# A change to a kernel

A Trainium2 kernel in Tile. Each change is traced through the code before it is run; then its result is given, and at the end why.

## The inputs

The reference program's inputs, by name, type and shape:

~~~text
x: float32 [16, 256, 256]
itok_B_0_6: int32 [16]
L0_cond_down_w: float32 [8, 256, 128]
L0_cond_down_b: float32 [8, 128]
L0_cond_up_w: float32 [8, 128, 256]
L0_cond_up_b: float32 [8, 256]
L0_cond_ln_g: float32 [8, 256]
L0_cond_ln_b: float32 [8, 256]
L0_ffn_gate_w: float32 [256, 8]
L0_ffn_gate_b: float32 [8]
L0_ffn_sh_w1: float32 [256, 1024]
L0_ffn_sh_b1: float32 [1024]
L0_ffn_sh_w2: float32 [1024, 256]
L0_ffn_sh_b2: float32 [256]
L0_ffn_ew1: float32 [8, 256, 1024]
L0_ffn_eb1: float32 [8, 1024]
L0_ffn_ew2: float32 [8, 1024, 256]
L0_ffn_eb2: float32 [8, 256]
~~~

## The kernel

This version passes the check below. Parts that the changes do not touch are left out, as marked.

~~~python
from contextlib import ExitStack, nullcontext
import concourse.bass as bass
import concourse.tile as tile
from concourse import mybir
from concourse.bass import ds
from concourse.masks import make_identity
from concourse._compat import with_exitstack
F32 = mybir.dt.float32
F16 = mybir.dt.float16
I32 = mybir.dt.int32
AF = mybir.ActivationFunctionType
ALU = mybir.AluOpType
AX = mybir.AxisListType
PSUM = bass.MemoryType.PSUM
DRAM = bass.MemoryType.DRAM
P = 128
NB = 16
S = 256
D = 256
FF = 1024
E = 8
NT = NB * S
NTILE = NT // P
NC = FF // P
KC = D // P
BLK = 256
NSTAT = 2
NFULL = 32 - NSTAT * E
STREAM = (0, (NFULL + 2) // 3, (NFULL + 2) // 3 + (NFULL + 1) // 3)
NHALF = 24
SURE = 5
TOP_AT = 18
# ... lines 33 to 39 stand in the diff
TG = 1024
P0_AT = 3
RATIO = 1.2
N_ACT = 10
N_TAB = 3
TINY = 75
N_AHEAD = 16
ALT = (3, 5, 7)
# ... lines 48 to 50 left out
POOLED = tuple(range(0, NB, 2))
# ... lines 52 to 56 left out
WCOLS = O_W2 + 2 * NC * D
TAILF = 11 + D
EXP_MASK = 0x7F800000
S_BITS = float((127 + 14 + 127) << 23)
R_BITS = float(14 << 23)
ROOT_S_BITS = float(204 << 23)
ROOT_R_BITS = float(50 << 23)
LN_EPS = 1e-5
RSQRT_SEED = float(0x5F3759DF)
@with_exitstack
def adapter_moe_kernel(
    ctx: ExitStack,
    tc: tile.TileContext,
    x: bass.AP,
    xT: bass.AP,
    ids: bass.AP,
    adp: bass.AP,
    rows: bass.AP,
    lngb: bass.AP,
    gate_w: bass.AP,
    gate_b: bass.AP,
    ew: bass.AP,
    eb2: bass.AP,
    sb2: bass.AP,
    out: bass.AP,
):
    nc = tc.nc
    keep = ctx.enter_context(tc.tile_pool(name="keep", bufs=1))
    hp = ctx.enter_context(tc.tile_pool(name="hp", bufs=2))
    dp = ctx.enter_context(tc.tile_pool(name="dp", bufs=1, space=DRAM))
    ps_a = ctx.enter_context(tc.tile_pool(name="ps_a", bufs=3, space=PSUM))
    ps_y = ctx.enter_context(tc.tile_pool(name="ps_y", bufs=1, space=PSUM))
    early = ctx.enter_context(ExitStack())
# ... lines 90 to 98 stand in the diff
    xlnT = const([P, NB, 2, KC, S], F16, "xlnT")
    wsh = const([P, WCOLS], F16, "wsh")
    tsh = const([P, 11], F32, "tsh")
    L = const([P, NTILE, E], F32, "L")
    oh = const([P, 2, NTILE, E], F32, "oh")
    m1 = const([P, NTILE], F32, "m1")
    sli = const([P, 2, NTILE], I32, "sli")
    tst = [const([P, TAILF], F32, f"tst{i}") for i in range(NBUF)]
    ident = const([P, P], F16, "ident")
    make_identity(nc, ident)
    def pow2_scales(m, s_bits, r_bits):
        n = m.shape[1]
        e = hp.tile([P, n], I32, tag=f"p2e{n}", name=f"p2e{n}")
        nc.vector.tensor_scalar(m, m, 1e-18, None, ALU.max)
        nc.vector.tensor_scalar(e, m.bitcast(I32), EXP_MASK, None, ALU.bitwise_and)
        nc.vector.tensor_scalar(s_bits.bitcast(I32), e, -1.0, S_BITS, ALU.mult, ALU.add)
        nc.vector.tensor_scalar(r_bits.bitcast(I32), e, R_BITS, None, ALU.subtract)
    def pow2_root_ops(v, s_bits, r_bits):
        n = v.shape[1]
        e = hp.tile([P, n], I32, tag=f"p2e{n}", name=f"p2e{n}")
        V = nc.vector
        return (
            lambda: V.tensor_scalar(v, v, 1e-36, None, ALU.max),
            lambda: V.tensor_scalar(
                e, v.bitcast(I32), 24, 23, ALU.logical_shift_right, ALU.logical_shift_left
            ),
            lambda: V.tensor_scalar(
                s_bits.bitcast(I32), e, -1.0, ROOT_S_BITS, ALU.mult, ALU.add
            ),
            lambda: V.tensor_scalar(r_bits.bitcast(I32), e, ROOT_R_BITS, None, ALU.add),
        )
    def pow2_root_scales(v, s_bits, r_bits):
        for f in pow2_root_ops(v, s_bits, r_bits):
            f()
    def allmax(dst, src):
        nc.gpsimd.partition_all_reduce(dst, src, P, bass.bass_isa.ReduceOp.max)
# ... lines 135 to 141 stand in the diff
    hbound = const([P, 1], F32, "hbound")
    mx = const([P, 2], F32, "mx")
    sx = const([P, 2], F32, "sx")
    rx = const([P, 2], F32, "rx")
    rlog = const([P, 1], F32, "rlog")
    gw = const([P, 2, KC, E], F16, "gw")
    def x_scales():
        nc.vector.tensor_reduce(amx0[:, 0:1], gb_t[:, 0:16], AX.X, ALU.max, apply_absolute_value=True)
        nc.vector.tensor_reduce(amx0[:, 1:2], gb_t[:, 16:32], AX.X, ALU.max, apply_absolute_value=True)
        nc.vector.tensor_reduce(amx0[:, 2:3], gw32, AX.XY, ALU.max, apply_absolute_value=True)
        allmax(amx, amx0)
        nc.vector.tensor_tensor(hbound, amx[:, 0:1], amx[:, 1:2], ALU.add)
        nc.vector.scalar_tensor_tensor(
            hbound, hbound, 2.0 * 256.0 * 256.0, hbound, ALU.mult, ALU.mult
        )
        nc.vector.tensor_scalar(mx[:, 0:1], amx[:, 0:1], 16.0, amx[:, 1:2], ALU.mult, ALU.add)
        nc.vector.tensor_copy(mx[:, 1:2], amx[:, 2:3])
        pow2_scales(mx, sx, rx)
        nc.vector.tensor_tensor(rlog, rx[:, 0:1], rx[:, 1:2], ALU.mult)
        nc.vector.tensor_scalar(gw[:, 0], gw32, sx[:, 1:2], None, ALU.mult)
        nc.vector.scalar_tensor_tensor(
            gw[:, 1], gw32, sx[:, 1:2], gw[:, 0], ALU.mult, ALU.subtract
        )
    pooled = []
    def anchor(ins):
        pooled[:] = [getattr(ins, "ins", ins)]
    def rsqrt(pool, r, var, n):
        V = nc.vector
        t = pool.tile([P, n], F32, tag=f"rs_t{n}", name="rs_t")
        a = pool.tile([P, n], F32, tag=f"rs_a{n}", name="rs_a")
        V.tensor_scalar(a, var, LN_EPS, None, ALU.add)
        yield
        V.tensor_scalar(
            r.bitcast(I32), a.bitcast(I32), -0.5, RSQRT_SEED, ALU.mult, ALU.add
        )
        yield
        for _ in range(3):
            V.scalar_tensor_tensor(t, r, -0.5, r, ALU.mult, ALU.mult)
            yield
            V.tensor_tensor(t, t, a, ALU.mult)
            yield
            V.scalar_tensor_tensor(r, t, 1.5, r, ALU.add, ALU.mult)
# ... lines 184 to 187 left out
    pyt = [ps_y.tile([P, 2, D], F32, tag=f"py{t}", name=f"py{t}") for t in range(2)]
# ... lines 189 to 191 left out
    def halves(w):
        return w[:, O_W1 : O_W1 + 2 * KC * FF], w[:, O_W2 : O_W2 + 2 * NC * D]
    def mlp_steps(xin, w, tail, evac, nt=2, act_hi=False, hh=None):
        n_tok = nt * P
        if hh is None:
            hh = hp.tile([P, 2, NC, BLK], F16, tag="hh", name="hh")
# ... lines 198 to 200 left out
        def g1(c):
# ... lines 202 to 215 left out
            nc.scalar.activation(
# ... lines 217 to 220 left out
                scale=tail[:, 8:9],
            )
            if c % 4 == 3:
                hi = hh[:, 0, c - 3 : c + 1, 0:n_tok]
                h4 = h32[:, :, 0:n_tok]
                if act_hi:
                    nc.scalar.activation(hi, h4, AF.Copy, scale=tail[:, 9:10])
                else:
                    nc.vector.tensor_scalar(hi, h4, tail[:, 9:10], None, ALU.mult)
                later.append(
                    lambda: nc.vector.scalar_tensor_tensor(
                        hh[:, 1, c - 3 : c + 1, 0:n_tok], h4, tail[:, 9:10], hi,
                        ALU.mult, ALU.subtract,
                    )
                )
        def g2(c):
# ... lines 237 to 240 left out
            q, t = c // 2 // nt * 2 + c % 2, c // 2 % nt
            seq = [
                (hl, wl, k)
                for k in range(q * 2, q * 2 + 2)
                for hl, wl in ((0, 0), (0, 1), (1, 0))
            ]
            for i, (hl, wl, k) in enumerate(seq):
                mm = nc.tensor.matmul(
                    py[t],
                    hh[:, hl, k, t * P : (t + 1) * P],
# ... lines 251 to 254 left out
                last_mm[:] = [getattr(mm, "ins", mm)]
            if q == 3 and c % 2:
                later.append(lambda: evac(t, py[t]))
        return g1, g2, nt
# ... lines 259 to 261 left out
    def settle(n):
        ins = None
        for f in later[:n]:
            ins = f()
            ins = getattr(ins, "ins", ins)
        del later[:n]
        return ins
    def unit_steps(unit):
        g1, g2, nt = unit
        prev, pn = pend.pop() if pend else (None, 0)
        pend.append((g2, nt))
# ... lines 273 to 284 left out
    def flush():
        g2, nt = pend.pop()
        settle(9)
        for c in range(4 * nt):
            g2(c)
        settle(9)
    def shared_unit(b, act_hi=False):
        def evac(t, py):
            dst = base[:, 2 * b + t, :]
            nc.vector.scalar_tensor_tensor(dst, py, tsh[:, 10:11], dst, ALU.mult, ALU.add)
        return mlp_steps(xlnT[:, b], halves(wsh), tsh, evac, act_hi=act_hi)
# ... lines 296 to 298 left out
    junk = [xlnT[:, NB - 2 : NB].rearrange("p b l k s -> p (b l k s)")]
    def alloc_wst(pool):
        i = len(wst)
        wst.append(pool.tile([P, WCOLS], F16, tag=f"wst{i}", name=f"wst{i}", bufs=1))
    def prep_half(e, h):
        n = 2056 - 8 * h
        if e in ALT:
            o = h * 2 * 2056
            t = xlnT.rearrange("p b l k s -> p (b l k s)")[:, o : o + 2 * n].bitcast(F32)
        else:
            t = wp.tile([P, 2056], F32, tag="wf", name="wf", bufs=2)
# ... lines 310 to 313 left out
    class Prep:
# ... lines 315 to 326 left out
        def bmax(self):
            nc.vector.tensor_reduce(
                self.m0[:, 1:2], self.wf[0][:, 2048:2056], AX.X, ALU.max,
# ... lines 330 to 333 left out
        def hscale_step(self, i):
            m = self.m
            if i == 0:
                nc.vector.scalar_tensor_tensor(
                    m[:, 1:2], m[:, 1:2], 2.0, m[:, 1:2], ALU.mult, ALU.mult
                )
            else:
                nc.vector.scalar_tensor_tensor(
                    m[:, 1:2], m[:, 0:1], hbound, m[:, 1:2], ALU.mult, ALU.add
# ... lines 343 to 350 left out
        def tail1(self, tl):
            nc.vector.tensor_copy(tl[:, 0:8], self.wf[0][:, 2048:2056])
            nc.vector.tensor_tensor(tl[:, 8:9], rx[:, 0:1], self.rc[:, 0:1], ALU.mult)
            nc.vector.tensor_copy(tl[:, 9:10], self.sc[:, 1:2])
        def tail2(self, tl):
            rc = self.rc
            ins = nc.vector.tensor_tensor(tl[:, 10:11], rc[:, 1:2], rc[:, 2:3], ALU.mult)
            return getattr(ins, "ins", ins)
# ... lines 359 to 373 left out
        def hi(self, h):
            w, o = self.weights(), (O_W1, O_W2)[h]
            n = 2048 // HIP
            for i in range(HIP):
                ins = nc.scalar.activation(
                    w[:, o + i * n : o + (i + 1) * n], self.wf[h][:, i * n : (i + 1) * n],
                    AF.Copy, scale=self.sc[:, 2 * h : 2 * h + 1],
                )
            return getattr(ins, "ins", ins)
        def lo_steps(self, h):
            w, o = self.weights(), (O_W1, O_W2)[h]
            n = 2048 // LOP
            for i in range(LOP):
                ins = nc.vector.scalar_tensor_tensor(
# ... lines 388 to 390 left out
                    ALU.mult, ALU.subtract,
                )
                yield getattr(ins, "ins", ins)
        def lo(self, h):
            return list(self.lo_steps(h))[-1]
        def split_steps(self):
            e, tail = self.e, tst[self.e % NBUF]
            nc.vector.tensor_copy(tail[:, 0:11], self.tl)
            nc.sync.dma_start(tail[:, 11 : 11 + D], eb2[e : e + 1, :].partition_broadcast(P))
# ... lines 400 to 407 left out
    def run(steps):
        for _ in steps:
# ... lines 410 to 414 left out
    def load_xT(ap, b):
        xTt = ap.tile([P, KC, S], F32, tag="xTt", name="xTt", bufs=4)
        nc.sync.dma_start(xTt, xT[b])
        return xTt
    def adapter_load(ap, b, early=None, xTt=None):
        xt = ap.tile([P, 2, D], F32, tag="xt", name="xt", bufs=6)
        nc.sync.dma_start(xt, x[b * S : (b + 1) * S, :].rearrange("(t p) d -> p t d", p=P))
        if xTt is None:
            xTt = load_xT(ap, b)
        if early is not None:
            early()
# ... lines 426 to 442 stand in the diff
                pz, wa[:, k * P : (k + 1) * P], xTt[:, k, :], start=k == 0, stop=k == KC - 1
            )
        zT = ap.tile([P, S], F32, tag="zT", name="zT")
        return zT, lambda: nc.scalar.activation(zT, pz, AF.Relu, bias=wa[:, 512:513])
    def adapter_up(loaded, zT):
        wa = loaded[2]
        py = ps_t.tile([P, 2, D], F32, tag="pt", name="pya")
        for t in range(2):
            nc.tensor.matmul(
                py[:, t, :], zT[:, t * P : (t + 1) * P], wa[:, 256:512], start=True, stop=True
            )
        return py
    def adapter_stats(ap, loads, pys):
        n = len(loads)
        st = ap.tile([P, 2 * n, 6], F32, tag=f"st{n}", name="st")
        mv = ap.tile([P, 2 * n, 2], F32, tag=f"mv{n}", name="mv")
        rstd = ap.tile([P, 2 * n], F32, tag=f"rstd{n}", name="rstd")
        for i in range(n):
            y = loads[i][0]
            nc.vector.tensor_tensor(y, pys[i], y, ALU.add)
            yield 600
            for t in range(2):
                nc.vector.bn_stats(st[:, 2 * i + t, :], y[:, t, :])
                yield 335
        for j in range(2 * n):
            nc.vector.bn_aggr(mv[:, j, :], st[:, j, :])
# ... lines 469 to 502 stand in the diff
        pt = ps_t.tile([P, 2, KC, S], F16, tag="pt", name="ptx")
        for t in range(2):
            for l in range(2):
# ... lines 506 to 512 stand in the diff
        return lambda: nc.scalar.activation(xlnT[:, b], pt, AF.Copy)
    turned = []
    def gate(b):
        pg = ps_t.tile([P, 2, E], F32, tag="pt", name="pg")
        for t in range(2):
            tok = slice(t * P, (t + 1) * P)
            seq = [(xl, wl, k) for k in range(KC) for xl, wl in ((0, 0), (0, 1), (1, 0))]
            for i, (xl, wl, k) in enumerate(seq):
                nc.tensor.matmul(
                    pg[:, t, :], xlnT[:, b, xl, k, tok], gw[:, wl, k, :],
                    start=i == 0, stop=i == len(seq) - 1,
                )
        return lambda: nc.vector.scalar_tensor_tensor(
            L[:, 2 * b : 2 * b + 2, :], pg, rlog,
            gateb_b.unsqueeze(1).broadcast_to([P, 2, E]), ALU.mult, ALU.add,
        )
    room = base[:, NTILE - 1, :].bitcast(I32)
    scratch = []
    def iota_f(n, name, base=0, step=1, cm=0, dt=F32):
        if dt is I32:
            ti = const([P, n], I32, name)
        else:
            o = sum(scratch)
            ti = room[:, o : o + n]
            scratch.append(n)
        nc.gpsimd.iota(ti, pattern=[[step, n]], base=base, channel_multiplier=cm)
        if dt is I32:
            return ti
        tf = const([P, n], dt, name)
# ... lines 542 to 551 stand in the diff
    nc.vector.memset(ones, 1.0)
    mc = const([P, len(GRPS) + 1, E], F16, "mc")
    nc.vector.memset(mc[:, 0, :], 0.0)
    def route_top(rp, g):
        V = nc.vector
        j0, GRP = G0[g], GRPS[g]
        TJ = [P, GRP, E]
        js = slice(j0, j0 + GRP)
        rev_b = rev8.unsqueeze(1).broadcast_to(TJ)
        def rt(shape, dt, name):
            return rp.tile(shape, dt, tag=name, name=name)
        def first_max(src, m, o):
            i = rt([P, GRP], F32, "imax")
            t = rt(TJ, F32, "fm")
            V.tensor_reduce(m, src, AX.X, ALU.max)
            yield
            V.tensor_tensor(t, src, m.unsqueeze(2).broadcast_to(TJ), ALU.is_ge)
            yield
            V.tensor_tensor(t, t, rev_b, ALU.mult)
            yield
            V.tensor_reduce(i, t, AX.X, ALU.max)
            yield
            V.tensor_tensor(o, rev_b, i.unsqueeze(2).broadcast_to(TJ), ALU.is_equal)
# ... lines 575 to 577 left out
        L2 = rt(TJ, F32, "L2")
        V.scalar_tensor_tensor(L2, oh[:, 0, js, :], -3.0e38, Lg, ALU.mult, ALU.add)
        yield
        m2 = rt([P, GRP], F32, "m2")
        yield from first_max(L2, m2, oh[:, 1, js, :])
        M = rt(TJ, F16, "M")
        V.tensor_tensor(M, oh[:, 0, js, :], oh[:, 1, js, :], ALU.add)
        yield
        ms = rt([P, E], F32, "ms")
        V.tensor_reduce(ms, M.rearrange("p j e -> p e j"), AX.X, ALU.add)
        yield
        V.tensor_tensor(mc[:, g + 1, :], mc[:, g, :], ms, ALU.add)
# ... lines 590 to 598 left out
    def route_slots(rp, g, M):
        V = nc.vector
        j0, GRP = G0[g], GRPS[g]
        TJ = [P, GRP, E]
        js = slice(j0, j0 + GRP)
        def rt(shape, dt, name):
            return rp.tile(shape, dt, tag=name, name=name)
        pr = ps_t.tile(TJ, F32, tag="pt", name="pr")
        nc.tensor.matmul(pr, ltri, M, start=True, stop=False)
        for j in range(GRP - 1):
            n = GRP - 1 - j
            nc.tensor.matmul(
                pr[:, j + 1 :, :], ones, M[:, j : j + 1, :].broadcast_to([P, n, E]),
                start=False, stop=False,
            )
        nc.tensor.matmul(
            pr, ones, mc[:, g : g + 1, :].broadcast_to(TJ), start=False, stop=True
        )
        slot = rt(TJ, F32, "slot")
        V.tensor_tensor(slot, pr, vbase.unsqueeze(1).broadcast_to(TJ), ALU.add)
        yield
        t2 = rt([P, 2, GRP, E], F32, "t2")
        V.tensor_tensor(
            t2, oh[:, :, js, :], slot.unsqueeze(1).broadcast_to([P, 2, GRP, E]), ALU.mult
        )
        yield
        sl = rt([P, 2, GRP], F32, "sl")
        V.tensor_reduce(sl, t2, AX.X, ALU.add)
        yield
# ... lines 628 to 643 stand in the diff
    def apart(group, ins):
        ins = getattr(ins, "ins", ins)
        tc.declare_no_dep(ins, group=group, reason="rows of the scatters differ")
        tc.add_to_no_dep_group(group, ins)
# ... lines 648 to 657 stand in the diff
    stat = const([P, 3], I32, "stat")
# ... lines 659 to 673 stand in the diff
    ident32 = const([P, P], F32, "ident32")
    nc.vector.tensor_copy(ident32, ident)
    counted = []
    def block_table(rp, ahead):
        V = nc.vector
        def rt(shape, dt, name):
            return rp.tile(shape, dt, tag=name, name=name)
        pc = ps_t.tile([P, E], F32, tag="pt", name="pc")
        mm = nc.tensor.matmul(pc, ones, mc[:, len(GRPS), :], start=True, stop=True)
        counted.append(getattr(mm, "ins", mm))
# ... lines 684 to 689 stand in the diff
        V.tensor_scalar(ni[:, 1, :], rest, 1, None, ALU.bitwise_and)
        V.tensor_tensor(ni[:, 0, :], rest, ni[:, 1, :], ALU.subtract)
        n = rt([P, 2, E], F32, "n")
        V.tensor_copy(n, ni)
        rb = rt([P, 2, E], F32, "rb")
        V.tensor_copy(rb[:, 0, :], rbase[:, 0, :])
        V.tensor_tensor(rb[:, 1, :], rbase[:, 1, :], rest, ALU.add)
        ea = rt([P, 2, E], F32, "ea")
        eb = rt([P, 2, E], F32, "eb")
        V.tensor_copy(ea, n)
        ends, dst = ea, eb
        for sh in (1, 2, 4):
            V.tensor_copy(dst[:, :, 0:sh], ends[:, :, 0:sh])
            V.tensor_tensor(dst[:, :, sh:], ends[:, :, sh:], ends[:, :, : E - sh], ALU.add)
            ends, dst = dst, ends
        odd0 = rt([P, 1], F32, "odd0")
        V.tensor_scalar(odd0, ends[:, 0, E - 1 : E], float(2 * NFULL), None, ALU.max)
        V.tensor_scalar(ends[:, 1, :], ends[:, 1, :], odd0, None, ALU.add)
        starts = rt([P, 2, E], F32, "starts")
        V.tensor_tensor(starts, ends, n, ALU.subtract)
# ... lines 710 to 742 stand in the diff
        )
        prev = rt([1, NFULL], I32, "prev")
        V.tensor_copy(prev[:, 1:], metaf[:, 0, 0 : NFULL - 1])
        for r, i in enumerate(STREAM):
            V.memset(prev[:, i : i + 1], E - 3 + r)
        V.tensor_tensor(metaf[:, 1, :], metaf[:, 0, :], prev, ALU.not_equal)
        V.tensor_scalar(metah, ei[:, POS_H:NPOS], E - 1, None, ALU.min)
        V.tensor_copy(used, ends[:, 1, E - 1 : E])
    w1t = const([P, NTILE], F32, "w1t")
    w2t = const([P, NTILE], F32, "w2t")
    def top2_weights(rp):
        V = nc.vector
        T8 = [P, NTILE, E]
        def rt(shape, name):
            return rp.tile(shape, F32, tag=name, name=name, bufs=1)
        tmp = rt(T8, "tmp")
        ex = rt(T8, "ex")
        V.tensor_tensor(tmp, L, m1.unsqueeze(2).broadcast_to(T8), ALU.subtract)
        nc.scalar.activation(ex, tmp, AF.Exp)
        rs = rt([P, NTILE], "rs")
        V.tensor_reduce(rs, ex, AX.X, ALU.add)
        V.reciprocal(rs, rs)
        pv = rt([P, 2, NTILE], "pv")
        for c in range(2):
            V.tensor_tensor(tmp, ex, oh[:, c], ALU.mult)
            V.tensor_reduce(pv[:, c, :], tmp, AX.X, ALU.add)
            V.tensor_tensor(pv[:, c, :], pv[:, c, :], rs, ALU.mult)
        den = rt([P, NTILE], "den")
        V.tensor_tensor(den, pv[:, 0, :], pv[:, 1, :], ALU.add)
        V.tensor_scalar(den, den, 1e-9, None, ALU.add)
        V.reciprocal(den, den)
        V.tensor_tensor(w1t, pv[:, 0, :], den, ALU.mult)
        V.tensor_tensor(w2t, pv[:, 1, :], den, ALU.mult)
    alloc_wst(keep)
# ... lines 777 to 784 stand in the diff
                    yield False
                yield True
        fillers = shared_steps()
        clock = {"pe": 0.0, "dve": 0.0, "tiny": 75.0}
        delayed = []
        def at(k, f):
            delayed.append([k, f])
# ... lines 792 to 796 left out
        def substep():
# ... lines 798 to 800 left out
            scatter_ids(SCAT)
# ... lines 802 to 810 left out
        def pe(ns, k=0):
            clock["pe"] += ns
            for _ in range(k):
                substep()
        def merge(*gens):
            res = [[] for _ in gens]
# ... lines 817 to 832 left out
        ld, hl, ys = {}, {}, {}
        with tc.manual_schedule(engines=ALLE | {ET.Pool}):
            nc.scalar.activation(warm, half, AF.Gelu_apprx_tanh)
            pw = ps_a.tile([P, BLK], F32, tag="pa", name="pw")
            for _ in range(N_WARM):
                nc.tensor.matmul(pw, ones, ones.unsqueeze(1).broadcast_to([P, 2, P]), start=True, stop=True)
            nc.sync.dma_start(ids_sb, ids)
            def first():
                nc.sync.dma_start(gb_t, lngb)
                nc.sync.dma_start(gw32, gate_w)
                xTs.append(load_xT(ap, 1))
            xTs = []
            ld[0] = adapter_load(ap, 0, first)
            wf = [prep_half(E, 0)]
            ld[1] = adapter_load(ap, 1, xTt=xTs[0])
            ld[2] = adapter_load(ap, 2)
# ... lines 849 to 855 stand in the diff
                f()
                return adapter_up(ld[b], z)
            def now(gen):
                return [v for v in gen if not (v is None or isinstance(v, int))]
            adapter_x(ap, ld[0])
            py = up(0)
            ps = Prep(E, wf)
# ... lines 863 to 866 left out
            def few(n):
                for _ in range(n):
# ... lines 869 to 882 left out
            hl[0] = adapter_hi(ap, 0)
            adapter_lo(0, hl[0])
            los = ps.lo_steps(0)
            next(los)
            copied = adapter_T(0, hl[0])()
            hi1 = getattr(copied, "ins", copied)
# ... lines 889 to 891 left out
        with (
            tc.manual_schedule(engines={ET.SP, ET.DVE, ET.Pool, ET.Activation}),
            tc.issue_after(hi1), tc.issue_after(turned[0]),
        ):
# ... lines 896 to 912 left out
            hl[1] = adapter_hi(ap, 1)
# ... lines 914 to 917 left out
            adapter_lo(1, hl[1])
# ... lines 919 to 927 left out
        with tc.manual_schedule(engines={ET.SP}):
            NP = NB // 2
            lev, pys, preps = [], first_py, None
            def rest(n):
                for _ in range(n):
# ... lines 933 to 947 left out
            def norm(bs, n):
                yield from rest(n)
                for i, b in enumerate(bs):
                    for j, ns in enumerate(adapter_ln(b, ys[b])):
                        yield ns
                        if i and j == 1:
                            hl[bs[0]] = adapter_hi(ap, bs[0])
                adapter_lo(bs[0], hl[bs[0]])
                yield 663
                hl[bs[1]] = adapter_hi(ap, bs[1])
                yield from rest(3)
                adapter_lo(bs[1], hl[bs[1]])
                yield 663
            def prep_calls():
                for _ in range(3):
# ... lines 963 to 965 left out
            def step(p):
# ... lines 967 to 975 left out
                if p == 1:
                    at(1, adapter_T(1, hl[1]))
# ... lines 978 to 1000 left out
                if p - 1 < NP:
                    ds_ = []
                    if p > 1:
                        for b in (2 * p - 2, 2 * p - 1):
                            ds_.append(at(1, adapter_T(b, hl[b])))
# ... lines 1006 to 1014 left out
            with tc.issue_after(last[0]), tc.issue_after(pooled[0]), tc.issue_after(hi1), tc.issue_after(turned[0]):
                for p in range(1, 4):
                    step(p)
            for p in range(4, NP + 3):
                step(p)
            while delayed:
                substep()
# ... lines 1022 to 1037 stand in the diff
        store_split(0)
        block_table(rp, ahead)
        nxt = Prep(2, prep_load(2))
        store_split(1)
        run(nxt.steps())
        store_split(2)
# ... lines 1044 to 1050 stand in the diff
        return dict(nt=2, pos=POS_F + 2 * i, ring=(E + d) % NBUF, meta=i)
    NS = NSTAT * E
    for s in range(NS):
        units.append(dict(nt=2, pos=2 * s, ring=s // NSTAT % NBUF, meta=None))
    for d in range(NFULL):
        units.append(full_unit(d))
        if d in HALF_AT:
            j = HALF_AT.index(d)
            units.append(dict(nt=1, pos=POS_H + j, ring=None, meta=j))
    NU = len(units)
    at_h = [s for s, u in enumerate(units) if u["nt"] == 1]
# ... lines 1062 to 1080 stand in the diff
        if u["nt"] == 2:
            e = nc.sync.value_load(metaf[0:1, 0, j : j + 1], min_val=0, max_val=E - 1)
            chg = nc.sync.value_load(metaf[0:1, 1, j : j + 1], min_val=0, max_val=1)
            kw = dict(cond=chg, cond_hint=False)
            u["w"], u["tail"] = halves(wst[u["ring"]]), tst[u["ring"]]
        else:
            e = nc.sync.value_load(metah[0:1, j : j + 1], min_val=0, max_val=E - 1)
            u["w"] = [
                wp.tile([P, 2056], F32, tag="wf", name="wf", bufs=2)[:, 0:2048].bitcast(F16)
                for _ in range(2)
            ]
            u["tail"] = cp.tile([P, TAILF], F32, tag="tsth", name="tsth", bufs=1)
        src = scr[ds(e, 1)].rearrange("o p f -> (o p) f")
# ... lines 1094 to 1107 stand in the diff
            ysb = cp.tile([P, D], F32, tag="ysb", name="ysb", bufs=4)
            with tc.issue_after(scaled[0]) if static else nullcontext():
                ins = nc.vector.scalar_tensor_tensor(
# ... lines 1111 to 1120 stand in the diff
            apart("ysc", ins)
# ... lines 1122 to 1128 stand in the diff
        for c in range(NC):
            g1(c)
            settle(9)
        for c in range(4):
            g2(c)
        settle(9)
    def combine_load(g):
        if g < NBUF:
# ... lines 1137 to 1147 stand in the diff
        j0 = 2 * b % (TG // P)
# ... lines 1149 to 1155 stand in the diff
                    nc.vector.scalar_tensor_tensor(
                        base[:, j, :], y, w[:, j : j + 1], base[:, j, :], ALU.mult, ALU.add
# ... lines 1158 to 1164 stand in the diff
            base[:, 2 * b : 2 * b + 2, :],
        )
    def add_x(b):
        xr = xlnT[:, 2 + b % 2].rearrange("p l k s -> p (l k s)").bitcast(F32)
        xr = xr.rearrange("p (t d) -> p t d", t=2)
        nc.sync.dma_start(xr, x[b * S : (b + 1) * S, :].rearrange("(t p) d -> p t d", p=P))
        bb = base[:, 2 * b : 2 * b + 2, :]
        nc.gpsimd.tensor_tensor(bb, bb, xr, ALU.add)
        nc.gpsimd.tensor_tensor(bb, bb, sb2_b.unsqueeze(1).broadcast_to([P, 2, D]), ALU.add)
    early.close()
    ps_c = ctx.enter_context(tc.tile_pool(name="ps_c", bufs=1, space=PSUM))
# ... lines 1176 to 1183 stand in the diff
            u["w"], u["tail"] = halves(wst[u["ring"]]), tst[u["ring"]]
# ... lines 1185 to 1192 stand in the diff
            if s < NS:
                e, r = s // NSTAT + 2, s % NSTAT
                if 2 < e < E:
                    if r == 0:
                        if e + 1 < E:
                            wf = prep_load(e + 1)
                        run(nxt.split_steps())
                        store_split(e)
                    elif e + 1 < E:
                        nxt = Prep(e + 1, wf)
                        run(nxt.scale_steps())
            if NS <= s + 2 < NU and units[s + 2]["nt"] == 2:
                block_weights(units[s + 2])
            if s in HLOAD:
                block_weights(HLOAD[s])
            if s == TOP_AT:
# ... lines 1209 to 1216 stand in the diff
            for j in range(SURE, SURE + 2):
                extra_half(j)
            with tc.If(count > 2 * NFULL + SURE + 2):
                for j in range(SURE + 2, NHALF):
                    extra_half(j)
        whole_unit()
        yl = {g: combine_load(g) for g in range(NT // TG)}
        for _ in fillers:
            pass
        for b in range(NB - 1):
            combine(b, yl[b * S // TG])
            store(b)
        combine(NB - 1, yl[NT // TG - 1])
        flush()
        store(NB - 1)
def _layout(i):
# ... lines 1233 to 1237 left out
    adp = np.concatenate([wd, a[pre + "up_w"], a[pre + "down_b"][:, :, None]], axis=2)
    rows = np.concatenate([a[pre + "up_b"], a[pre + "ln_g"], a[pre + "ln_b"]], axis=1)
    lngb = np.concatenate(
        [a[pre + "ln_g"].reshape(P, 16), a[pre + "ln_b"].reshape(P, 16)], axis=1
# ... lines 1242 to 1246 left out
    ew = np.concatenate(
        [
            w1.reshape(n, KC, P, NC, P).transpose(0, 2, 3, 1, 4).reshape(n, P, KC * FF),
            b1.reshape(n, NC, P).transpose(0, 2, 1),
            w2.reshape(n, NC, P, D).transpose(0, 2, 1, 3).reshape(n, P, NC * D),
        ],
        axis=2,
    )
    return {
        "x": x.reshape(NT, D),
        "xT": x.reshape(NB, S, KC, P).transpose(0, 3, 2, 1),
        "ids": a["itok_B_0_6"].reshape(1, NB),
        "adp": adp,
        "rows": rows,
# ... lines 1261 to 1265 left out
        "sb2": a[ffn + "sh_b2"].reshape(1, D),
    }
def kernel(**inputs):
# ... lines 1269 to 1283 left out
    args.append(nc.dram_tensor("out_0_dram", (NT, D), F32, kind="ExternalOutput").ap())
# ... lines 1285 to 1287 left out
    return r.results[0]["out_0_dram"].reshape(NB, S, D)
~~~

## The check

Each version is built for the chip and then run in the instruction-level simulator with its race detector on. The run must end, and the outputs must be finite and agree with the reference within bounds. A version can fail by a data race, a semaphore race, a deadlock, NaN or inf, wrong values, a read of memory that it has not written, or a refusal by the build. The simulator fills memory that was never written with NaN and refuses most reads of bytes that still belong to an earlier tile. Tile gives a tile its slot at its first write; tiles of one tag take their slots in the order in which the code first writes them, while other ready work may be reordered; a deadlock over slots is found when the kernel is built.

## Change 1, to the kernel above

~~~diff
--- before.py
+++ after.py
@@ -33,7 +33,11 @@
 POS_F = 2 * NSTAT * E
 POS_H = POS_F + 2 * NFULL
 NPOS = POS_H + NHALF
-NV = E * NT + (NPOS - POS_F) * P
+ESH = 6
+EBLK = 1 << ESH
+NULLB = E * EBLK
+NV = (NULLB + 1) * P
+PW = 544
 NBUF = 3
 GRPS = (4, 4, 4, 4, 4, 4, 4, 4)
 G0 = tuple(sum(GRPS[:g]) for g in range(len(GRPS) + 1))
@@ -90,9 +94,8 @@
     ps_t = early.enter_context(tc.tile_pool(name="ps_t", bufs=3, space=PSUM))
     scr = dp.tile([E, P, WCOLS], F16, tag="scr", name="scr")
     scrt = dp.tile([E, P, TAILF], F32, tag="scrt", name="scrt")
-    xrow = dp.tile([NT, 2 * D], F16, tag="xrow", name="xrow")
-    idx = dp.tile([NV, 1], I32, tag="idx", name="idx")
-    yrow = dp.tile([2 * NT + NV, D], F32, tag="yrow", name="yrow")
+    xslot = dp.tile([NV, PW], F16, tag="xslot", name="xslot")
+    yrow = dp.tile([2 * NT + (E + 1) * P, D], F32, tag="yrow", name="yrow")
     def const(shape, dt, name):
         return keep.tile(shape, dt, tag=name, name=name)
     base = const([P, NTILE, D], F32, "base")
@@ -135,7 +138,6 @@
     ids_sb = const([1, NB], I32, "ids_sb")
     gw32 = const([P, KC, E], F32, "gw32")
     gb_t = const([P, 32], F32, "gb_t")
-    sb2_b = const([P, D], F32, "sb2_b")
     gateb_b = const([P, E], F32, "gateb_b")
     amx0 = const([P, 3], F32, "amx0")
     amx = const([P, 3], F32, "amx")
@@ -426,17 +428,20 @@
         pid = nc.sync.value_load(ids_sb[0:1, b : b + 1], min_val=0, max_val=7)
         wa = ap.tile([P, 513], F32, tag="wa", name="wa", bufs=4)
         nc.sync.dma_start(wa, adp[ds(pid, 1)].rearrange("o p f -> (o p) f"))
-        rw = ap.tile([P, 3, D], F32, tag="rw", name="rw", bufs=6)
+        ub = ap.tile([P, 1, D], F32, tag="ub", name="ub", bufs=2)
+        row = rows[ds(pid, 1), :]
+        nc.sync.dma_start(ub[:, 0, :], row[:, 0:D].partition_broadcast(P))
+        rw = ap.tile([P, 2, D], F32, tag="rw", name="rw", bufs=6)
         nc.sync.dma_start(
-            rw.rearrange("p r d -> p (r d)"), rows[ds(pid, 1), :].partition_broadcast(P)
+            rw.rearrange("p r d -> p (r d)"), row[:, D : 3 * D].partition_broadcast(P)
         )
-        return xt, xTt, wa, rw
+        return xt, xTt, wa, rw, ub
     def adapter_x(ap, loaded):
-        y, xTt, wa, rw = loaded
-        anchor(nc.gpsimd.tensor_tensor(y, y, rw[:, 0:1, :].broadcast_to([P, 2, D]), ALU.add))
+        y, xTt, wa, rw, ub = loaded
+        anchor(nc.gpsimd.tensor_tensor(y, y, ub.broadcast_to([P, 2, D]), ALU.add))
         return y, xTt, wa, rw
     def adapter_z(ap, loaded):
-        y, xTt, wa, rw = loaded
+        y, xTt, wa, rw = loaded[:4]
         pz = ps_t.tile([P, S], F32, tag="pt", name="pz")
         for k in range(KC):
             nc.tensor.matmul(
@@ -469,34 +474,37 @@
             yield
         yield from rsqrt(ap, rstd, mv[:, :, 1], 2 * n)
         for i in range(n):
-            y, xTt, wa, rw = loads[i]
+            y, xTt, wa, rw = loads[i][:4]
             yield (rw, y, mv[:, 2 * i : 2 * i + 2, :], rstd[:, 2 * i : 2 * i + 2])
     def adapter_ln(b, st):
         rw, y, mv, rstd = st
         xn = base[:, 2 * b : 2 * b + 2, :]
         for t in range(2):
             nc.vector.scalar_tensor_tensor(
-                y[:, t, :], y[:, t, :], mv[:, t, 0:1], rw[:, 1, :], ALU.subtract, ALU.mult
+                y[:, t, :], y[:, t, :], mv[:, t, 0:1], rw[:, 0, :], ALU.subtract, ALU.mult
             )
             yield 396
         for t in range(2):
             nc.vector.scalar_tensor_tensor(
-                xn[:, t, :], y[:, t, :], rstd[:, t : t + 1], rw[:, 2, :], ALU.mult, ALU.add
+                xn[:, t, :], y[:, t, :], rstd[:, t : t + 1], rw[:, 1, :], ALU.mult, ALU.add
             )
             yield 396
+    pay = {}
+    def payload(ap, b):
+        g = b // 2
+        if g not in pay:
+            scatter_ids(sum(j // 4 <= g - 3 for _, j in todo))
+            pay[g] = ap.tile([P, 4, PW], F16, tag="pay", name="pay", bufs=3)
+        return pay[g][:, 2 * (b % 2) : 2 * (b % 2) + 2, :]
     def adapter_hi(ap, b):
-        hl = ap.tile([P, 2, 2, D], F16, tag="hl", name="hl")
+        hl = payload(ap, b)
         xn = base[:, 2 * b : 2 * b + 2, :]
-        nc.scalar.activation(hl[:, :, 0, :], xn, AF.Copy, scale=sx[:, 0:1])
+        nc.scalar.activation(hl[:, :, 0:D], xn, AF.Copy, scale=sx[:, 0:1])
         return hl
     def adapter_lo(b, hl):
         xn = base[:, 2 * b : 2 * b + 2, :]
         ins = nc.vector.scalar_tensor_tensor(
-            hl[:, :, 1, :], xn, sx[:, 0:1], hl[:, :, 0, :], ALU.mult, ALU.subtract
-        )
-        nc.sync.dma_start(
-            xrow[b * S : (b + 1) * S, :].rearrange("(t p) f -> p t f", p=P),
-            hl.rearrange("p t l d -> p t (l d)"),
+            hl[:, :, D : 2 * D], xn, sx[:, 0:1], hl[:, :, 0:D], ALU.mult, ALU.subtract
         )
         return getattr(ins, "ins", ins)
     def adapter_T(b, hl):
@@ -506,7 +514,7 @@
                 for k in range(KC):
                     ins = nc.tensor.transpose(
                         pt[:, l, k, t * P : (t + 1) * P],
-                        hl[:, t, l, k * P : (k + 1) * P],
+                        hl[:, t, l * D + k * P : l * D + (k + 1) * P],
                         ident,
                     )
         turned[:] = [getattr(ins, "ins", ins)]
@@ -542,10 +550,10 @@
         nc.vector.tensor_copy(tf, ti)
         return tf
     rev8 = iota_f(E, "rev8", base=E, step=-1)
-    vbase = iota_f(E, "vbase", step=NT)
+    vbase = iota_f(E, "vbase", step=EBLK * P)
     iota128 = iota_f(P, "iota128", dt=F16)
     iota_p = iota_f(1, "iota_p", cm=1)
-    tokid = iota_f(2 * NTILE, "tokid", step=P, cm=1, dt=I32)
+    padbase = iota_f(E, "padbase", step=EBLK * P, cm=1)
     ltri = const([P, P], F16, "ltri")
     nc.vector.tensor_scalar(ltri, iota128, iota_p, None, ALU.is_gt)
     ones = const([P, P], F16, "ones")
@@ -628,16 +636,24 @@
         ins = V.tensor_copy(sli[:, :, js], sl)
         routed[:] = [getattr(ins, "ins", ins)]
         yield
-        todo.extend((c, j) for j in range(j0, j0 + GRP) for c in range(2))
+        todo.extend((c, j) for c in range(2) for j in range(j0, j0 + GRP))
     todo = []
     def scatter_ids(n):
         for _ in range(min(n, len(todo))):
             c, j = todo.pop(0)
+            rows = pay[j // 4]
             with tc.issue_after(pooled[0]):
+                if j % 4 == 0:
+                    nc.gpsimd.iota(
+                        rows[:, :, 2 * D : PW].bitcast(I32),
+                        pattern=[[2 * P, 4], [0, (PW - 2 * D) // 2]],
+                        base=2 * P * j + c,
+                        channel_multiplier=2,
+                    )
                 ins = nc.gpsimd.indirect_dma_start(
-                    out=idx[:, :],
+                    out=xslot[:, :],
                     out_offset=bass.IndirectOffsetOnAxis(ap=sli[:, c, j : j + 1], axis=0),
-                    in_=tokid[:, c * NTILE + j : c * NTILE + j + 1],
+                    in_=rows[:, j % 4, :],
                     in_offset=None,
                 )
             apart("isc", ins)
@@ -648,10 +664,8 @@
     metaf = const([1, 2, NFULL], I32, "metaf")
     metah = const([1, NHALF], I32, "metah")
     used = const([P, 1], I32, "used")
-    itab = const([P, NPOS], I32, "itab")
-    gtab = const([P, NPOS], I32, "gtab")
-    NTH = NT // P
-    PAD = E * NTH
+    rowt = const([1, NPOS], I32, "rowt")
+    PAD = NULLB
     pos = const([P, 1], F32, "pos")
     nc.vector.tensor_scalar(pos, iota_p, float(POS_F), None, ALU.subtract)
     urow = const([P, 1], F32, "urow")
@@ -659,15 +673,20 @@
     statf = const([P, 3], F32, "statf")
     nc.gpsimd.iota(stat[:, 0:1], pattern=[[1, 1]], base=0, channel_multiplier=1)
     nc.vector.tensor_scalar(
-        stat[:, 1:2], stat[:, 0:1], NSTAT, 5, ALU.logical_shift_right, ALU.logical_shift_left
+        stat[:, 1:2], stat[:, 0:1], NSTAT, ESH, ALU.logical_shift_right, ALU.logical_shift_left
     )
     nc.vector.tensor_scalar(stat[:, 2:3], stat[:, 0:1], 2 * NSTAT - 1, None, ALU.bitwise_and)
     nc.vector.tensor_copy(statf, stat)
     nc.vector.tensor_tensor(urow, statf[:, 1:2], statf[:, 2:3], ALU.add)
+    statk = const([P, 1], F32, "statk")
+    nc.vector.tensor_copy(statk, statf[:, 2:3])
+    mine = const([P, E], F32, "mine")
+    nc.vector.tensor_scalar(mine, vbase, 1.0 / P, statf[:, 1:2], ALU.mult, ALU.is_equal)
     dynp = const([P, 1], F32, "dynp")
     nc.vector.tensor_scalar(dynp, pos, 0.0, None, ALU.is_ge)
     nc.vector.tensor_scalar(statf[:, 0:1], pos, float(PAD), urow, ALU.add, ALU.subtract)
     nc.vector.scalar_tensor_tensor(urow, statf[:, 0:1], dynp, urow, ALU.mult, ALU.add)
+    nc.vector.tensor_scalar(mine, mine, float(2 * NULLB), None, ALU.mult)
     rbase = const([P, 2, E], F32, "rbase")
     nc.vector.tensor_scalar(rbase[:, 0, :], vbase, 1.0 / P, float(2 * NSTAT - PAD), ALU.mult, ALU.add)
     nc.vector.tensor_scalar(rbase[:, 1, :], vbase, 1.0 / P, float(2 * NSTAT - 1 - PAD), ALU.mult, ALU.add)
@@ -684,6 +703,22 @@
         nh = rt([P, E], I32, "nh")
         V.tensor_scalar(nh, pc, float(P - 1), None, ALU.add)
         V.tensor_scalar(nh, nh, 7, None, ALU.logical_shift_right)
+        nhf = rt([P, E], F32, "nhf")
+        V.tensor_copy(nhf, nh)
+        none = rt([P, 1], F32, "none")
+        V.scalar_tensor_tensor(nhf, nhf, statk, mine, ALU.is_le, ALU.mult)
+        V.tensor_reduce(none, nhf, AX.X, ALU.add)
+        V.tensor_tensor(none, none, urow, ALU.add)
+        padi = rt([P, E], I32, "padi")
+        V.tensor_tensor(padi, pc, padbase, ALU.add)
+        for e in range(E):
+            ins = nc.gpsimd.indirect_dma_start(
+                out=xslot[:, :],
+                out_offset=bass.IndirectOffsetOnAxis(ap=padi[:, e : e + 1], axis=0),
+                in_=padrow,
+                in_offset=None,
+            )
+            apart("isc", ins)
         rest = rt([P, E], I32, "rest")
         V.tensor_scalar(rest, nh, 2 * NSTAT, 0, ALU.subtract, ALU.max)
         ni = rt([P, 2, E], I32, "ni")
@@ -710,33 +745,19 @@
         V.tensor_tensor(rb, rb, starts, ALU.subtract)
         sel = rt([P, 2, E], F32, "sel")
         row = rt([P, 1], F32, "row")
-        rowi = rt([P, 1], I32, "rowi")
         V.scalar_tensor_tensor(sel, starts, pos, rb, ALU.is_le, ALU.mult)
         V.scalar_tensor_tensor(rb, ends, pos, sel, ALU.is_gt, ALU.mult)
         V.tensor_reduce(row, rb, AX.XY, ALU.add)
-        V.tensor_scalar(row, row, urow, float(NV // P - 1), ALU.add, ALU.min)
-        V.tensor_copy(rowi, row)
-        itT = rt([P, P], I32, "itT")
-        nc.gpsimd.indirect_dma_start(
-            out=itT[0:NPOS, :],
-            out_offset=None,
-            in_=idx.rearrange("(r c) o -> r (c o)", c=P),
-            in_offset=bass.IndirectOffsetOnAxis(ap=rowi[0:NPOS, 0:1], axis=0),
-        )
-        itf = rt([P, P], F32, "itf")
-        V.tensor_copy(itf[0:NPOS, :], itT[0:NPOS, :])
+        V.tensor_scalar(row, row, none, float(NULLB), ALU.add, ALU.min)
         with tc.issue_after(counted[0]):
             ahead()
-        pi = ps_t.tile([P, P], F32, tag="pt", name="pi")
         pr = ps_t.tile([1, P], F32, tag="pt", name="prow")
         with tc.issue_after(last_mm[0]):
-            nc.tensor.transpose(pi[:, 0:NPOS], itf[0:NPOS, :], ident32[0:NPOS, 0:NPOS])
             nc.tensor.transpose(pr, row, ident32)
-        V.tensor_copy(itab, pi[:, 0:NPOS])
-        V.tensor_scalar(gtab, itab, NT - 1, None, ALU.bitwise_and)
         ei = rt([1, P], I32, "ei")
         V.tensor_copy(ei, pr)
-        V.tensor_scalar(ei, ei, 5, None, ALU.logical_shift_right)
+        V.tensor_copy(rowt, ei[:, 0:NPOS])
+        V.tensor_scalar(ei, ei, ESH, None, ALU.logical_shift_right)
         V.tensor_scalar(
             metaf[:, 0, :], ei[:, POS_F:POS_H].rearrange("o (i c) -> o i c", c=2)[:, :, 0],
             E - 1, None, ALU.min,
@@ -777,8 +798,6 @@
     wp = ctx.enter_context(tc.tile_pool(name="wp", bufs=2))
     rp = ctx.enter_context(tc.tile_pool(name="rp", bufs=1))
     with tc.tile_pool(name="ap", bufs=2) as ap:
-        fill = xlnT[:, NB - 3].rearrange("p l k s -> p (l k s)").bitcast(I32)[:, 0 : NV // P]
-        nc.gpsimd.iota(fill, pattern=[[1, NV // P]], base=2 * NT, channel_multiplier=NV // P)
         def shared_steps():
             for b in range(NB):
                 for _ in unit_steps(shared_unit(b, act_hi=b < N_ACT or b >= ACT_T)):
@@ -849,7 +868,6 @@
             wf.append(prep_half(E, 1))
             nc.sync.dma_start(gateb_b, gate_b.partition_broadcast(P))
             ld[3] = adapter_load(ap, 3)
-            nc.sync.dma_start(idx.rearrange("(p c) o -> p (c o)", p=P), fill)
             x_scales()
             def up(b):
                 z, f = adapter_z(ap, ld[b])
@@ -1022,16 +1040,24 @@
             if preps is not None:
                 run(preps)
             scatter_ids(99)
-            nc.sync.dma_start(sb2_b, sb2.partition_broadcast(P))
     cp = ctx.enter_context(tc.tile_pool(name="cp", bufs=3))
     alloc_wst(cp)
     alloc_wst(cp)
+    sb2_b = cp.tile([P, D], F32, tag="sb2_b", name="sb2_b", bufs=1)
+    padrow = cp.tile([P, PW], F16, tag="padrow", name="padrow", bufs=1)
     hhx = cp.tile([P, 2, NC, P], F16, tag="hhx", name="hhx", bufs=1)
     junk[0] = hhx.rearrange("p l c s -> p (l c s)")
     def ahead():
         for _ in range(N_AHEAD):
             next(fillers)
     with tc.manual_schedule(engines={ET.SP}):
+        nc.gpsimd.memset(padrow[:, 0 : 2 * D], 0.0)
+        nc.gpsimd.iota(
+            padrow[:, 2 * D : PW].bitcast(I32), pattern=[[0, (PW - 2 * D) // 2]],
+            base=2 * NT, channel_multiplier=1,
+        )
+        nc.sync.dma_start(xslot[NULLB * P : NV, :], padrow)
+        nc.sync.dma_start(sb2_b, sb2.partition_broadcast(P))
         wf = prep_load(1)
         with tc.issue_after(routed[0]):
             run(Prep(1, wf).steps())
@@ -1044,7 +1070,6 @@
     with tc.issue_after(counted[0]):
         for _ in range(N_TAB):
             whole_unit()
-    last_gather = []
     units = []
     def full_unit(d):
         i = STREAM[d % 3] + d // 3
@@ -1062,19 +1087,6 @@
     HLOAD = {
         max(NS - 2, (at_h[i - 1] if i else 0) + 2): units[h] for i, h in enumerate(at_h)
     }
-    def block_gather(u):
-        nt = u["nt"]
-        xg = cp.tile([P, 2, 2 * D], F16, tag="xg", name="xg", bufs=3)
-        for t in range(nt):
-            q = u["pos"] + t
-            ins = nc.gpsimd.indirect_dma_start(
-                out=xg[:, t, :],
-                out_offset=None,
-                in_=xrow[:, :],
-                in_offset=bass.IndirectOffsetOnAxis(ap=gtab[:, q : q + 1], axis=0),
-            )
-        last_gather[:] = [getattr(ins, "ins", ins)]
-        u["xg"] = xg
     def block_weights(u):
         j = u["meta"]
         kw = {}
@@ -1094,14 +1106,21 @@
         nc.sync.dma_start(u["tail"], scrt[ds(e, 1)].rearrange("o p f -> (o p) f"), **kw)
         for w, lo in zip(u["w"], (O_W1, O_W2)):
             nc.sync.dma_start(w, src[:, lo : lo + 4096], **kw)
+    blocks = xslot.rearrange("(r c) f -> r c f", c=P)
     def block_T(u):
         xgT = cp.tile([P, 2, KC, BLK], F16, tag="xgT", name="xgT", bufs=3)
+        ids = cp.tile([P, 2, 2], F16, tag="idt", name="idt", bufs=4)
         for t in range(u["nt"]):
+            q = u["pos"] + t
+            r = nc.sync.value_load(rowt[0:1, q : q + 1], min_val=0, max_val=NULLB)
+            src = blocks[ds(r, 1)].rearrange("o c f -> (o c) f")
             nc.sync.dma_start_transpose(
                 out=xgT[:, :, :, t * P : (t + 1) * P].rearrange("p l k s -> p (l k) s"),
-                in_=u["xg"][:, t, :],
+                in_=src[:, 0 : 2 * D],
             )
+            nc.sync.dma_start(ids[:, t, :], src[:, 2 * D : 2 * D + 2])
         u["xgT"] = xgT
+        u["ids"] = ids
     def block_unit(u, hh=None):
         nt, tail, static = u["nt"], u["tail"], u["meta"] is None
         def evac(t, py):
@@ -1111,10 +1130,9 @@
                     ysb, py, tail[:, 10:11], tail[:, 11 : 11 + D], ALU.mult, ALU.add
                 )
             evacuated[:] = [getattr(ins, "ins", ins)]
-            q = u["pos"] + t
             ins = nc.gpsimd.indirect_dma_start(
                 out=yrow[:, :],
-                out_offset=bass.IndirectOffsetOnAxis(ap=itab[:, q : q + 1], axis=0),
+                out_offset=bass.IndirectOffsetOnAxis(ap=u["ids"][:, t, :].bitcast(I32), axis=0),
                 in_=ysb,
                 in_offset=None,
             )
@@ -1122,7 +1140,6 @@
         return mlp_steps(u["xgT"], u["w"], tail, evac, nt, hh=hh)
     def extra_half(j):
         u = dict(nt=1, pos=POS_H + j, ring=None, meta=j)
-        block_gather(u)
         block_weights(u)
         block_T(u)
         g1, g2, _ = block_unit(u, hhx)
@@ -1137,11 +1154,12 @@
             yl = wst[g]
         else:
             yl = xlnT[:, 0:8].rearrange("p b l k s -> p (b l k s)")
-        yl = yl.bitcast(F32).rearrange("p (c j d) -> p c j d", c=2, d=D)
-        for c in range(2):
-            r0 = c * NT + g * TG
+        yl = yl.bitcast(F32).rearrange("p (j c d) -> p j c d", c=2, d=D)
+        for h in range(2):
+            r0 = 2 * (g * TG + h * TG // 2)
             nc.sync.dma_start(
-                yl[:, c], yrow[r0 : r0 + TG, :].rearrange("(j p) d -> p j d", p=P)
+                yl[:, 4 * h : 4 * h + 4].rearrange("p j c d -> p j (c d)"),
+                yrow[r0 : r0 + TG, :].rearrange("(j p c) d -> p j (c d)", p=P, c=2),
             )
         return yl
     def combine(b, yl):
@@ -1149,7 +1167,7 @@
         for t in range(2):
             j = 2 * b + t
             for c, w in ((0, w1t), (1, w2t)):
-                y = yl[:, c, j0 + t, :]
+                y = yl[:, j0 + t, c, :]
                 if c == 1 and b in POOLED:
                     nc.scalar.activation(y, y, AF.Copy, scale=w[:, j : j + 1])
                 else:
@@ -1158,7 +1176,7 @@
                     )
         if b in POOLED:
             bb = base[:, 2 * b : 2 * b + 2, :]
-            nc.gpsimd.tensor_tensor(bb, bb, yl[:, 1, j0 : j0 + 2, :], ALU.add)
+            nc.gpsimd.tensor_tensor(bb, bb, yl[:, j0 : j0 + 2, 1, :], ALU.add)
     def store(b):
         nc.sync.dma_start(
             out[b * S : (b + 1) * S, :].rearrange("(t p) d -> p t d", p=P),
@@ -1176,8 +1194,6 @@
     spots[:] = [(ps_a, "pa")] * 3 + [(ps_c, "pc")]
     py2[1] = [ps_c.tile([P, D], F32, tag=f"pz{t}", name=f"pz{t}") for t in range(2)]
     with tc.manual_schedule(engines={ET.SP}):
-        for u in units[:3]:
-            block_gather(u)
         nxt = Prep(3, prep_load(3))
         run(nxt.scale_steps())
         for u in units[:NS]:
@@ -1185,8 +1201,6 @@
         block_T(units[0])
         block_T(units[1])
         for s, u in enumerate(units):
-            if s + 3 < NU:
-                block_gather(units[s + 3])
             for n, _ in enumerate(unit_steps(block_unit(u))):
                 if n == 6 and s + 2 < NU:
                     block_T(units[s + 2])
@@ -1209,8 +1223,7 @@
                 with tc.issue_after(evacuated[0]):
                     top2_weights(cp)
             if TOP_AT < s <= TOP_AT + NB:
-                with tc.issue_after(last_gather[0]):
-                    add_x(s - TOP_AT - 1)
+                add_x(s - TOP_AT - 1)
         settle(9)
         count = nc.values_load(used[0:1, 0:1], min_val=0, max_val=2 * NFULL + NHALF)
         with tc.If(count > 2 * NFULL + SURE):
~~~

### Trace

1. Hunks in order.
- Constants: `EBLK = 64`, `NULLB = 512`, `NV = 513 * 128 = 65664`, `PW = 544`.
- DRAM: `xrow` and `idx` go; new `xslot [NV, 544]` F16; `yrow` has 8192 + 1152 = 9344 rows.
- `sb2_b` moves from `keep` to `cp`.
- `adapter_load`: `rw` splits into `ub` (bufs=2) and `rw [P,2,D]` (bufs=6); indices shift.
- `payload`: tag `pay [P,4,544]`, bufs=3, replaces `hl`; the `xrow` store goes; the transposes are re-indexed.
- `vbase` step 8192; `padbase` replaces `tokid`.
- `scatter_ids`: iota into the tail of `pay`, whole rows scattered into `xslot`; `todo` is c-major.
- `rowt`, `statk`, `mine` are new; `block_table` gains pad scatters and `none`, and loses the `idx` gather.
- `padrow` is written and copied to the null block.
- `block_gather` goes; `block_T` transposes from DRAM and loads `ids`; the evac scatter uses `ids`.
- `combine_load` and `combine` read interleaved rows; `add_x` loses its `issue_after`.

2. Do two slots of `ub` suffice? The start loads `ld[0]`, `ld[1]`, `ld[2]`, `ld[3]` in the block opened by `tc.manual_schedule(engines=ALLE | {ET.Pool})`. `ub` of load 2 needs the slot of load 0, and load 3 that of load 1. The only reader of `ub` is the Pool add in `adapter_x`. So the SP queue stops at the `ub` DMA of load 2 until `adapter_x(ap, ld[0])` has run.

3. What does `adapter_x(ld[0])` wait for? Its data are `xt` and `ub` of load 0, issued earlier on SP. With Pool in the manual set, it also follows the Pool work written before it in the block. `x_scales()` is written before it and holds `allmax(amx, amx0)`. That needs the DVE reduces of `gb_t` and `gw32`, which `first()` loads inside load 0, ahead of the stall. Slot 0 therefore frees without anything behind the stalled DMA.

4. Load 3 needs `adapter_x(ld[1])`. SP order: load 2, `prep_half(E, 1)`, `gateb_b`, then load 3. So both weight halves of `Prep(E, wf)` are issued before the second stall, and no SP DMA printed in this block follows load 3, because the `idx` fill and the `xrow` stores are removed. The place of `adapter_x(ld[1])` is in lines left out. The same holds for the distance between load and `adapter_x` in `step`. No cycle shows in the printed lines.

5. `pay` slots. Group g covers batches 2g and 2g+1, that is token tiles 4g..4g+3, matching `GRPS` of 4. Tile g takes the slot of tile g-3. Before the tile call, `scatter_ids(sum(j // 4 <= g - 3 ...))` empties the entries of groups up to g-3, which sit at the front of `todo`. For g=3 that is at most the 8 entries of group 0, provided `route_slots` of group 0 has already been traced. If it has not, the first write of `pay[3]` on ACT waits for scatters that depend on later work; the pipeline order is in `step`, which is left out. The flush is the printed guard.

6. Tail of `pay`. Columns 512..544 are 32 F16, so 16 I32 at byte 1024, aligned; the pattern gives 4 x 16. With c-major order, c=0 runs j0..j0+3, then c=1. At `j % 4 == 0` the iota writes `256*j + c + 256*r + 2p` = 2·token + c. The c=1 iota overwrites bytes that four c=0 scatters read. `apart("isc", ins)` is applied to the scatter only; the iota is not put in the group, so its write-after-read edge on those scatters is tracked on the tile. All 544 columns of a row are written before its first scatter: hi by ACT, lo by DVE, tail by iota. Routing of the group comes after both lo writes, through `adapter_T` and `gate`.

7. Rows of `xslot`. A slot is `e*8192 + rank`, with rank < count ≤ 4096. Pad rows are `count + e*8192 + p`, at most 4096 + 127 < 8192, so disjoint from real rows and from other experts. The largest is 7·8192 + 4223 < 65536. The null block, rows 65536..65663, has one writer, the SP DMA from `padrow`, and no scatter reaches it. `padrow` is assigned before `block_table(rp, ahead)` is called, and its memset and iota cover all 544 columns. `room` holds 8 + 8 + 128 + 1 + 8 = 153 of 256 words.

8. Are unwritten blocks read? Static position p < 32: `stat[:,1] = (p >> 2) << 6`, k = `p & 3`, `urow = 64e + k`. `mine` is 1024 where `vbase/128 = 64e` matches. `nhf <= k` adds 1024, and `min(..., 512)` gives the null block. With count 300, nh = 3: blocks 0..2 are read; rows 300..383 are covered by pad rows 300..427; k=3 goes to null. With count 0, all four go to null. `nh` uses 127 + count shifted by 7, the ceiling.

9. Dynamic positions: `urow = pos + 512`; `rb = 64e + 4 - 512 - starts`; the sum is `64e + 4 + pos - starts`, below block nh. The odd half gives `64e + 3 + rest` = 64e + nh - 1. Unassigned positions give `pos + 512`, clamped to 512. For 32 ≤ p < 88, `mine` is zero for p ≥ 32 since `(p >> 2)*64 ≥ 512` matches no expert. `ei >> 6` is at most 8, clamped to 7. NPOS = 32 + 32 + 24 = 88 ≤ 128.

10. `block_T`. The source is `[128, 512]` F16 in DRAM, the destination SBUF, issued from SP: this fits the constraints under "DMA Transpose (X-bar)" in the Trainium skill, DMA: Bandwidth & Descriptors (HWDGE, 2-byte dtype, partitions a multiple of 16). All transposes stay on one stream. The read of `xslot` is outside the `isc` group, so it follows every scatter and the null copy. `ids[:, t, :]` is 2 F16 at byte 4t, one aligned I32. For nt=1 only t=0 is written and read. `idt` has 4 slots: `block_T(s+2)` is traced during unit s, while the evacs of s-1 are pending, so s-1..s+2 are live, exactly 4.

11. `yrow`. Real rows 2·token + c are each written once. Pad ids are 8192 + p ≤ 8319 < 9344, unique within one DMA. Different DMAs in group `ysc` now write the same junk rows without order. The printed `declare_no_dep` exempts that group, and `combine_load` reads rows below 8192 only. Whether the detector still reports the overlap, the Trainium skill does not say. The extra 9·128 rows suggest room for per-expert junk, yet only 128 are used; even with per-expert rows, those of the null block would be shared. This remains a possible race.

12. `combine_load`: g=0,h=1 gives r0 = 1024; g=3,h=1 gives 2·(3072+512) = 7168, ending at 8192. Row `r0 + 256j + 2p + c` matches step 6. `yl[:, j0+t, c, :]` agrees. `sb2_b` is loaded before `add_x`. The dropped `issue_after` was a queue-order hint; data edges on `base` and `xlnT` remain.

13. Space per partition. In `ap`: `pay` 3·4352 = 13056 against `hl` 2·2048 = 4096; `ub` + `rw` 2048 + 12288 = 14336 against 18432; net +4864. `keep` loses 1024 + 256 + 704 and gains about 420. `cp` drops `xg` (6144) and gains about 2150. The total cannot be formed from the printed lines.

14. Weighing. No fault is certain on the printed lines. Possible ones, in order of meeting: a slot cycle on `ub` or `pay` in lines left out, then the overlapping junk writes in `yrow`. The riskiest new read, blocks of `xslot`, is closed by the pad scatters and `V.tensor_scalar(row, row, none, float(NULLB), ALU.add, ALU.min)`. The forecast is a pass, with moderate confidence.

Verdict before the run: it passes the check (chance of passing: 57 in 100).

### Result

The version deadlocked.

~~~text
DeadlockException: Deadlock detected!
Tile idt_9556 (needed by I-9539, BassTileConditionalBlock from kernel.py::1229) is waiting for a slot of tag 'idt' (without tag= or offset=, a tile's tag is its name) of pool 'cp' (bufs=4); only 1 of that tag's slots is held (by idt_9173), but this control-flow block can't start until as many are free as its body uses.
If the tiles on a line above must be live at the same time, raise bufs= for their tag or give some of them another tag.
  line 1298, in kernel: with _tile.TileContext(nc) as tc:
~~~

## Trying a fix

The message says the conditional block I-9539 cannot start: its body writes tiles of tag `idt` (bufs=4), it needs as many free as it uses, and `idt_9173` holds one. The outer `tc.If` covers j = 5, 6 and, nested, 7 to 23: 19 calls of `extra_half`, hence 19 `idt` tiles for four slots, so it wants all four. `unit_steps` leaves each unit's `g2` and evac in `pend`, so the last of `units` is evacuated by `whole_unit()` after the block, and only there is `u["ids"]` read. Holder and block wait on each other. Change 1's `ids` tile set this off; `itab` lay in `keep`. Step 10 counted live tiles only in the loop. The body needs slots that nothing outside holds: a tag of its own. One more buffer would be claimed too. `xgT` is read in `g1` only, so it does not carry the same hold.

~~~diff
--- before.py
+++ after.py
@@ -1108,7 +1108,7 @@
             nc.sync.dma_start(w, src[:, lo : lo + 4096], **kw)
     blocks = xslot.rearrange("(r c) f -> r c f", c=P)
-    def block_T(u):
+    def block_T(u, tag="idt"):
         xgT = cp.tile([P, 2, KC, BLK], F16, tag="xgT", name="xgT", bufs=3)
-        ids = cp.tile([P, 2, 2], F16, tag="idt", name="idt", bufs=4)
+        ids = cp.tile([P, 2, 2], F16, tag=tag, name=tag, bufs=4)
         for t in range(u["nt"]):
             q = u["pos"] + t
@@ -1142,5 +1142,5 @@
         u = dict(nt=1, pos=POS_H + j, ring=None, meta=j)
         block_weights(u)
-        block_T(u)
+        block_T(u, "idth")
         g1, g2, _ = block_unit(u, hhx)
         for c in range(NC):
~~~

All four `idth` slots are free when the block starts, and `idt_9173` may stay held until its evac. Inside the body each half ends its evac before the next begins, so four slots recycle. The new tag holds 8 bytes of data per slot and partition, a small addition after padding. The deadlock may have hidden the junk rows 8192 to 8319 of `yrow`, which many scatters write without order; a race report there is the main doubt. Chance of passing: 66 in 100.

The patched version failed with a data race.

~~~text
RaceCondition: Single-core race (core 0)
WRITE(yrow_75) without proper synchronization with prior op WRITE(yrow_75) that updates DMASW5_49 to 224, but this WRITE only waited on DMASW5_49 >= 208. Both are SDMA packets (numbered per (queue, engine) ring, over the whole run, in the order their producers registered them): prior is packet #109 on SWDGE queue 0 (qPoolDynamic) engine 1; current is packet #110 on SWDGE queue 0 (qPoolDynamic) engine 8: different SDMA engines of one queue, and nothing but a waited semaphore orders packets across engines. Remedy: wait the earlier DMA's semaphore before issuing the later one, or keep every packe [cut]
[cut]
~~~

### A second try, on top of the first

The deadlock is gone; a second fault that it hid shows. Two writes of `yrow` overlap: packet #109 on engine 1 and #110 on engine 8 of qPoolDynamic, and the later waited only for 208 of 224 on DMASW5_49. The message is cut after that. Step 11 named the shared junk rows. Pad ids are 8192 + p whatever the expert, because every pad scatter and the null block send `padrow`. Expert counts shift the rows inside their blocks, so one id sits on different partitions, likely hence the two engines. Change 1's `base=2 * NT` ids set this off: `fill` gave each pad slot its own id. Per-expert ids would leave the null block, read at many positions, colliding. A repair can give each position and partition a junk row of its own; only evac knows `u["pos"] + t`. A minimum there keeps real ids, provided pad ids exceed every junk row.

~~~diff
--- before.py
+++ after.py
@@ -96,5 +96,5 @@
     scrt = dp.tile([E, P, TAILF], F32, tag="scrt", name="scrt")
     xslot = dp.tile([NV, PW], F16, tag="xslot", name="xslot")
-    yrow = dp.tile([2 * NT + (E + 1) * P, D], F32, tag="yrow", name="yrow")
+    yrow = dp.tile([2 * NT + NPOS * P, D], F32, tag="yrow", name="yrow")
     def const(shape, dt, name):
         return keep.tile(shape, dt, tag=name, name=name)
@@ -1055,5 +1055,5 @@
         nc.gpsimd.iota(
             padrow[:, 2 * D : PW].bitcast(I32), pattern=[[0, (PW - 2 * D) // 2]],
-            base=2 * NT, channel_multiplier=1,
+            base=2 * NT + NPOS * P, channel_multiplier=1,
         )
         nc.sync.dma_start(xslot[NULLB * P : NV, :], padrow)
@@ -1131,7 +1131,11 @@
                 )
             evacuated[:] = [getattr(ins, "ins", ins)]
+            dest = u["ids"][:, t, :].bitcast(I32)
+            nc.vector.scalar_tensor_tensor(
+                dest, stat[:, 0:1], float(2 * NT + (u["pos"] + t) * P), dest, ALU.add, ALU.min
+            )
             ins = nc.gpsimd.indirect_dma_start(
                 out=yrow[:, :],
-                out_offset=bass.IndirectOffsetOnAxis(ap=u["ids"][:, t, :].bitcast(I32), axis=0),
+                out_offset=bass.IndirectOffsetOnAxis(ap=dest, axis=0),
                 in_=ysb,
                 in_offset=None,
~~~

Real ids stay below 8192 and pass the minimum unchanged. Pad ids start at 19456, so each becomes 8192 + 128q + p, at most 19455, the last row of `yrow`, and no two positions share one. All values are exact below 2^24, and no SBUF tile is added. Remaining risks: integer operands in `scalar_tensor_tensor`, and a further fault in `xslot` that the race stopped from showing. Both look smaller than the fault removed. Chance of passing: 80 in 100.

The patched version passed the check.

The run confirms both patches together; the patched version was not run on a chip. The patch cures both faults. It costs four tiny slots, one DVE operation per evac and a `yrow` of 19456 rows instead of 9344. The rows that raced hold junk: `combine_load` reads only rows below 8192, so the outputs did not rest on the order of those writes. The second try's "only evac knows" is false: `block_T` has `q = u["pos"] + t` and could take the minimum. The first try's `whole_unit()` and its "`xgT` is read in `g1` only" guess at left-out lines.

## Why change 1 failed

The deciding rule comes from the message: a control-flow block starts only when as many slots of a tag are free as its body uses. Before the change the pending evac read `itab`, a `const` tile written before the block, so its offsets held no slot of a tag in which the body writes a tile.

The second rule is that the queue does not order DMA writes to one row: as the message puts it, nothing but a waited semaphore orders packets across engines, and within one ring a later write is not ordered after an earlier write. `apart("ysc", ins)` takes away Tile's edges between the scatters on the ground that their rows differ, and the race detector still compares the rows written. Before the change `fill` kept that ground true.

On a chip. The build stops while the instructions are being ordered, so no program exists and nothing reaches a chip.

The trace in hindsight. Step 10 looked at the tag and closed too early: "exactly 4" counted the main loop only. The diff prints `block_T(u)` inside `extra_half` and the outer `tc.If`, and the kernel prints the calls of `extra_half`, the inner `tc.If`, and `whole_unit()` after both blocks. The step had already noted that evacs are pending one unit late, but did not follow that to the last unit.

Step 14 listed slot cycles only on `ub` and `pay`. Its "No fault is certain on the printed lines" also passed over the shared junk rows, which the printed lines show. Step 11 found the second fault and left it open as "a possible race"; the second run bore it out. `declare_no_dep` removes an edge and does not make rows differ, so the shared ids alone called for a forecast of failure. The patched version gives each position and partition its own junk row.

To carry over. When a change adds a tagged tile to a helper that is also called inside a `tc.If` body, check whether a tile of that tag written before the block is still read after it, for example by a deferred `evac`. The block needs as many free slots as its body uses before it can start, so such a tile does harm when the slots left beside it are too few. And where scatters are declared free of dependence because their rows differ, check that this holds for the junk rows as well.
